# Attention stage: Q and K projections moved from fp32 to split float32r operands, with the pair loop regrouped by batch

A Trainium2 kernel in raw Bass, reviewed for correctness before it was run.

## The reference

~~~python
import numpy as np
import jax
import jax.numpy as jnp
def _softmax(x, axis=-1):
    return jax.nn.softmax(x, axis=axis)
def _gelu(x):
    return jax.nn.gelu(x, approximate=True)
def _silu(x):
    return jax.nn.silu(x)
def _sigmoid(x):
    return jax.nn.sigmoid(x)
def _layernorm(x, axis=-1, eps=1e-05):
    m = jnp.mean(x, axis=axis, keepdims=True)
    v = jnp.var(x, axis=axis, keepdims=True)
    return (x - m) / jnp.sqrt(v + eps)
def _scatter_add(tgt, idx, src, axis=0):
    return tgt.at[idx].add(src)
def _segment_sum(src, seg, n):
    return jax.ops.segment_sum(src, seg, n)
kernel_name = 'mk_seq_postln_d1_jaxref_r4_9e87a6'
def setup_inputs(seed: int=0):
    np.random.seed(seed)
    _w = jnp.asarray
    def _L0_attn_setup():
        import jax, jax.numpy as jnp
        import numpy as np
        B, T, C = (64, 64, 256)
        N_HEAD, HEAD_SIZE, KV_RANK = (16, 64, 128)
        BLOCK_SIZE = 64
        key = jax.random.key(seed)
        ks = jax.random.split(key, 5)
        HD = N_HEAD * HEAD_SIZE
        def init(k, shape):
            fan_in = shape[0]
            bound = 1.0 / np.sqrt(fan_in)
            return jax.random.uniform(k, shape, jnp.float32, -bound, bound)
        return {'x': jax.random.normal(ks[0], (B, T, C), jnp.float32), 'w_kv_down': init(ks[1], (C, KV_RANK)), 'w_kv_up': init(ks[2], (KV_RANK, 2 * HD)), 'w_q': init(ks[3], (C, HD)), 'w_out': init(ks[4], (HD, C))}
    _L0_attn_in = _L0_attn_setup()
    def _L0_ffn_setup():
        import jax, jax.numpy as jnp
        import numpy as np
        DIM = 256
        NUM_EXPERTS = 8
        HIDDEN = 1024
        CAP_FACTOR = 2.0
        B, S = (4, 512)
        key = jax.random.key(seed)
        ks = jax.random.split(key, 6)
        scale_r = 1.0 / np.sqrt(DIM)
        scale_1 = 1.0 / np.sqrt(DIM)
        scale_2 = 1.0 / np.sqrt(HIDDEN)
        return {'x': jax.random.normal(ks[0], (B, S, DIM), dtype=jnp.float32), 'router_w': jax.random.uniform(ks[1], (NUM_EXPERTS, DIM), jnp.float32, -scale_r, scale_r), 'w1': jax.random.uniform(ks[2], (NUM_EXPERTS, DIM, HIDDEN), jnp.float32, -scale_1, scale_1), 'b1': jax.random.uniform(ks[3], (NUM_EXPERTS, HIDDEN), jnp.float32, -scale_1, scale_1), 'w2': jax.random.uniform(ks[4], (NUM_EXPERTS, HIDDEN, DIM), jnp.float32, -scale_2, scale_2), 'b2': jax.random.uniform(ks[5], (NUM_EXPERTS, DIM), jnp.float32, -scale_2, scale_2)}
    _L0_ffn_in = _L0_ffn_setup()
    _d = {'L0_attn_x': _L0_attn_in['x'], 'L0_attn_w_kv_down': _L0_attn_in['w_kv_down'], 'L0_attn_w_kv_up': _L0_attn_in['w_kv_up'], 'L0_attn_w_q': _L0_attn_in['w_q'], 'L0_attn_w_out': _L0_attn_in['w_out'], 'L0_ffn_router_w': _L0_ffn_in['router_w'], 'L0_ffn_w1': _L0_ffn_in['w1'], 'L0_ffn_b1': _L0_ffn_in['b1'], 'L0_ffn_w2': _L0_ffn_in['w2'], 'L0_ffn_b2': _L0_ffn_in['b2']}
    _x0 = _d['L0_attn_x']
    _d['L0_attn_x'] = jax.random.normal(jax.random.fold_in(jax.random.key(seed), 1), (8, 1024, 256), dtype=_x0.dtype)
    del _x0
    return _d
def reference(L0_attn_x, L0_attn_w_kv_down, L0_attn_w_kv_up, L0_attn_w_q, L0_attn_w_out, L0_ffn_router_w, L0_ffn_w1, L0_ffn_b1, L0_ffn_w2, L0_ffn_b2):
    def _L0_attn_ref(x, w_kv_down, w_kv_up, w_q, w_out):
        import jax, jax.numpy as jnp
        import numpy as np
        B, T, C = (64, 64, 256)
        N_HEAD, HEAD_SIZE, KV_RANK = (16, 64, 128)
        BLOCK_SIZE = 64
        Bx, Tx, Cx = x.shape
        HD = N_HEAD * HEAD_SIZE
        latent_kv = x @ w_kv_down
        kv = latent_kv @ w_kv_up
        k, v = (kv[..., :HD], kv[..., HD:])
        k = k.reshape(Bx, Tx, N_HEAD, HEAD_SIZE)
        v = v.reshape(Bx, Tx, N_HEAD, HEAD_SIZE)
        q = (x @ w_q).reshape(Bx, Tx, N_HEAD, HEAD_SIZE)
        scale = HEAD_SIZE ** (-0.5)
        att = jnp.einsum('bqhd,bkhd->bhqk', q, k) * scale
        causal = jnp.tril(jnp.ones((Tx, Tx), dtype=bool))
        att = jnp.where(causal, att, -jnp.inf)
        att = jax.nn.softmax(att, axis=-1)
        y = jnp.einsum('bhqk,bkhd->bqhd', att, v)
        y = y.reshape(Bx, Tx, HD)
        return y @ w_out
    def _L0_ffn_ref(x, router_w, w1, b1, w2, b2):
        import jax, jax.numpy as jnp
        import numpy as np
        DIM = 256
        NUM_EXPERTS = 8
        HIDDEN = 1024
        CAP_FACTOR = 2.0
        B, S = (4, 512)
        Bz, Sz, Dz = x.shape
        E = router_w.shape[0]
        capacity = max(1, int(Sz * CAP_FACTOR / E) + 1)
        scores = jax.nn.softmax(jnp.einsum('bsd,ed->bse', x, router_w), axis=-1)
        scores_t = jnp.swapaxes(scores, 1, 2)
        gate_vals, sel_idx = jax.lax.top_k(scores_t, capacity)
        b_idx = jnp.arange(Bz)[:, None, None]
        tokens = x[b_idx, sel_idx]
        h = jnp.einsum('becd,edh->bech', tokens, w1) + b1[None, :, None, :]
        h = jax.nn.gelu(h, approximate=False)
        y = jnp.einsum('bech,ehd->becd', h, w2) + b2[None, :, None, :]
        gated = y * gate_vals[..., None]
        out = jnp.zeros_like(x).at[b_idx, sel_idx].add(gated)
        return out
    x = L0_attn_x
    x = _layernorm(x + _L0_attn_ref(x, L0_attn_w_kv_down, L0_attn_w_kv_up, L0_attn_w_q, L0_attn_w_out), axis=-1)
    x = _layernorm(x + _L0_ffn_ref(x, L0_ffn_router_w, L0_ffn_w1, L0_ffn_b1, L0_ffn_w2, L0_ffn_b2), axis=-1)
    return x
_drawn_inputs = setup_inputs
def setup_inputs(seed=0):
    import zlib
    import numpy as np
    out = dict(_drawn_inputs(seed))
    spreads = {}
    factors = {'L0_attn_w_kv_down': 3.317,
     'L0_attn_w_kv_up': 3.225,
     'L0_attn_w_q': 8.0,
     'L0_attn_w_out': 3.342,
     'L0_ffn_b1': 8.0,
     'L0_ffn_b2': 8.0}
    for name, (base, spread) in spreads.items():
        noise = np.random.default_rng([zlib.crc32(name.encode()), seed]).standard_normal(out[name].shape)
        drawn = base * np.exp(spread * noise) if base else spread * noise
        out[name] = jnp.asarray(drawn.astype(out[name].dtype))
    for name, factor in factors.items():
        out[name] = (out[name] * factor).astype(out[name].dtype)
    return out
~~~

## The kernel before

This version passed the check below.

Parts that the change does not touch are left out, as marked.

~~~python
from contextlib import ExitStack
from types import SimpleNamespace
import numpy as np
import concourse.bass as bass
from concourse import mybir
F32 = mybir.dt.float32
F32R = mybir.dt.float32r
BF16 = mybir.dt.bfloat16
I32 = mybir.dt.int32
U32 = mybir.dt.uint32
ALU = mybir.AluOpType
ACT = mybir.ActivationFunctionType
AX = mybir.AxisListType
P = 128
B, T, C = 8, 1024, 256
NTOK = B * T
NH, HS, RANK = 16, 64, 128
HD = NH * HS
NPAIR = NH // 2
SCALE = HS ** -0.5
NE, HID = 8, 1024
CAP = int(T * 2.0 / NE) + 1
FULL = CAP // P
LEFT = FULL * P
ROUNDS = -(-CAP // 8)
EPS = 1e-5
KC = C // P
MASKED = -1e37
HALF = 512
QT = T // P
BH = B * NE
def latent_stage(nc, x_t, w_down, lat_d):
    XB = 4
    with ExitStack() as ctx:
        sb = lambda n, s, d=F32: ctx.enter_context(nc.sbuf_tensor(n, s, d))
        sem = lambda n: ctx.enter_context(nc.semaphore(n))
# ... lines 37 to 39 left out
        ps = [ctx.enter_context(nc.psum_tensor(f"a_ps{u}", [P, T], F32)) for u in range(2)]
# ... lines 41 to 45 left out
        def _(sp):
            def load_x(b, v):
                sp.dma_start(xt[v][:], x_t.rearrange("(k p) (b t) -> p k b t", p=P, t=T)[:, :, bass.ds(b, 1), :]
                             .rearrange("p k o t -> p k (o t)")).then_inc(x_in[v], 16)
            sp.dma_start(wd[:], w_down.rearrange("(k p) r -> p k r", p=P)).then_inc(w_in, 16)
            for v in range(XB):
                load_x(v, v)
            with sp.Fori(1, B // XB) as i:
                for v in range(XB):
                    b = XB * i + v
                    sp.wait_ge(lat_done, b - XB + 2)
                    load_x(b, v)
        @block.tensor
        def _(pe):
            for signal in (lat_done, lat_copied, *lat_out):
                pe.sem_inc(signal, 1)
            pe.wait_ge(w_in, 16)
            with pe.Fori(0, B // XB) as i:
                for v in range(XB):
                    b = XB * i + v
                    pe.wait_ge(x_in[v], 16 * i + 16)
                    if v >= 2:
                        pe.wait_ge(lat_copied, b)
                    else:
                        pe.wait_ge(lat_copied, XB * i + 1)
                    for c in range(T // HALF):
                        for k in range(KC):
                            mm = pe.matmul(ps[v % 2][:, c * HALF:(c + 1) * HALF], wd[:, k, :],
                                           xt[v][:, k, c * HALF:(c + 1) * HALF], start=(k == 0), stop=(k == KC - 1))
                    mm.then_inc(lat_done, 1)
        @block.scalar
        def _(act):
            with act.Fori(0, B // XB) as i:
                for v in range(XB):
                    b, u = XB * i + v, v % 2
                    act.wait_ge(lat_done, b + 2)
                    act.wait_ge(lat_out[u], 16 * (XB // 2 * i + v // 2) + 1)
                    act.activation(lat[u][:], ps[u][:], ACT.Copy).then_inc(lat_copied, 1)
                    act.wait_ge(lat_copied, b + 2)
                    act.dma_start(lat_d[bass.ds(b, 1), :, :].rearrange("o p t -> p (o t)"),
                                  lat[u][:]).then_inc(lat_out[u], 16)
            for u in range(2):
                act.wait_ge(lat_out[u], 16 * (B // 2) + 1)
def attention_stage(nc, x_t, w_q, w_k, w_v, lat_d, y_d):
    NPAIRS = B * NPAIR
    CH = 24
    Q_AT, K_AT, V_AT = (12, 15), (2, 5), (8, 10)
    with ExitStack() as ctx:
        sb = lambda n, s, d=F32: ctx.enter_context(nc.sbuf_tensor(n, s, d))
        pb = lambda n, s, d=F32: ctx.enter_context(nc.psum_tensor(n, s, d))
        sem = lambda n: ctx.enter_context(nc.semaphore(n))
        ident = sb("ident", [P, P])
        ident_b = sb("ident_b", [P, P], BF16)
        mask_b = sb("mask_b", [P, P], BF16)
        xt = sb("b_xt", [P, KC, T])
        lat = sb("b_lat", [P, T])
        wq = [sb(f"wq{u}", [P, KC, P]) for u in range(2)]
        wk = [sb(f"wk{u}", [P, P]) for u in range(2)]
        wv = [sb(f"wv{u}", [P, P]) for u in range(2)]
        q_hl = [[sb(f"q_hl{u}{h}", [P, T], F32R) for h in range(2)] for u in range(2)]
        k_hh = [[sb(f"k_hh{u}{h}", [P, T], F32R) for h in range(2)] for u in range(2)]
        k_lo = [sb(f"k_lo{u}", [P, T], F32R) for u in range(2)]
        v = [sb(f"v{u}", [P, QT, P]) for u in range(2)]
        prob = [sb(f"prob{i}", [P, T]) for i in range(4)]
        prob_t = [sb(f"prob_t{g}", [P, 2, 4 * (g + 1), HALF]) for g in range(2)]
        neg_max = sb("neg_max", [P, 4])
        total = sb("total", [P, 4])
# ... lines 113 to 116 left out
        o_ps = pb("o_ps", [P, HALF])
        j_ps = pb("j_ps", [P, HALF])
        passed = sem("b_passed")
        const_ready, x_in, lat_in = sem("const_ready"), sem("b_x_in"), sem("b_lat_in")
        w_in = [sem(f"b_w_in{u}") for u in range(2)]
        scores_done, max_done, exp_done, inv_done, norm_done = (
            sem(n) for n in ("scores_done", "max_done", "exp_done", "inv_done", "norm_done"))
        turned = sem("turned")
        copied = [sem("copied_a"), sem("copied_d")]
        pv_done = [sem(f"pv_done{g}") for g in range(2)]
        y_copied = sem("y_copied")
        y_out = [sem(f"y_out{g}") for g in range(2)]
        proj_done, high_done, low_done, v_copied, k_doubled = (
            sem(n) for n in ("proj_done", "high_done", "low_done", "v_copied", "k_doubled"))
        block = ctx.enter_context(nc.Block())
        def step(s):
            return s // 8, 4 * (s // 8) + s % 8 // 2, s % 2
        def chunks(s):
            g, q, _ = step(s)
            return [((s if g == 0 else 8 + 2 * (s - 8)) + c, 4 * c, min(4, q + 1 - 4 * c)) for c in range(g + 1)]
        def halves(c):
            return slice(c * HALF, (c + 1) * HALF)
        def over_pairs(eng, first, slots):
            first()
            slots(0, 0, 0, 2)
            with eng.Fori(0, NPAIRS // 2 - 1) as i:
                for u in range(2):
                    slots(2 * i + u, u, 1, 2)
                    slots(2 * i + u + 1, 1 - u, 0, 1)
            slots(NPAIRS - 2, 0, 1, 1)
            slots(NPAIRS - 1, 1, 0, 0)
            slots(NPAIRS - 1, 1, 1, 0)
        @block.gpsimd
        def _(pool):
            for free in (*pv_done, y_copied, *y_out):
                pool.sem_inc(free, 1)
            pool.memset(ident[:], 0.0).then_inc(const_ready, 1)
            pool.wait_ge(const_ready, 1)
            pool.affine_select(out=ident[:], in_=ident[:], compare_op=ALU.not_equal, fill=1.0, base=0,
                               pattern=[[-1, P]], channel_multiplier=1).then_inc(const_ready, 1)
            pool.wait_ge(const_ready, 2)
            pool.tensor_copy(ident_b[:], ident[:]).then_inc(const_ready, 1)
            pool.memset(mask_b[:], 0.0).then_inc(const_ready, 1)
            pool.wait_ge(const_ready, 4)
            pool.affine_select(out=mask_b[:], in_=mask_b[:], compare_op=ALU.is_ge, fill=MASKED, base=0,
                               pattern=[[-1, P]], channel_multiplier=1).then_inc(const_ready, 1)
            def norm(n, s):
                q = step(s % 16)[1]
                pr = prob[s % 4][:, 0:(q + 1) * P]
                pool.wait_ge(inv_done, 16 * n + s + 1)
                pool.sem_inc(passed, 1)
                pool.tensor_scalar(pr, pr, inv[:, s % 4:s % 4 + 1], 1.0, ALU.mult, ALU.mult).then_inc(norm_done, 1)
            def first():
                norm(0, 0)
                norm(0, 1)
            def slots(n, u, g, after):
                for s in range(8 * g, 8 * g + 8):
                    if s < 14 or after:
                        norm(n, s + 2)
            over_pairs(pool, first, slots)
        @block.sync
        def _(sp):
            xt_v = x_t.rearrange("(k p) (b t) -> p k b t", p=P, t=T)
            def load_weights(m, u):
                sp.dma_start(wq[u][:], w_q.rearrange("(k p) (m c) -> p k m c", p=P, c=P)[:, :, bass.ds(m, 1), :]
                             .rearrange("p k o c -> p k (o c)")).then_inc(w_in[u], 16)
                sp.dma_start(wk[u][:], w_k[:, bass.ds(m * P, P)]).then_inc(w_in[u], 16)
                sp.dma_start(wv[u][:], w_v[:, bass.ds(m * P, P)]).then_inc(w_in[u], 16)
            def load_x(b):
                sp.dma_start(xt[:], xt_v[:, :, bass.ds(b, 1), :].rearrange("p k o t -> p k (o t)")).then_inc(x_in, 16)
            def load_latent(b):
                sp.dma_start(lat[:], lat_d[bass.ds(b, 1), :, :].rearrange("o p t -> p (o t)")).then_inc(lat_in, 16)
            def store_y(b, m, g):
                sp.wait_ge(y_copied, 2 * (NPAIR * b + m) + g + 2)
                sp.sem_inc(passed, 1)
                sp.dma_start(y_d[bass.ds(2 * b + g, 1), :, bass.ds(m, 1), :].rearrange("o p m c -> p (o m c)"),
                             y[g][:]).then_inc(y_out[g], 16)
            def double_keys(n, u):
                sp.wait_ge(high_done, 8 * n + 8)
                for h in range(2):
                    own, other = slice(64 * h, 64 * h + 64), slice(64 - 64 * h, 128 - 64 * h)
                    sp.dma_start(k_hh[u][h][other, :].bitcast(F32), k_hh[u][h][own, :].bitcast(F32)).then_inc(k_doubled, 16)
            def turn(b, m, u, weights=True, keys=True, reload=True):
                n = NPAIR * b + m
                if reload and m_is(m, NPAIR - 2):
                    sp.wait_ge(proj_done, 6 * n + 12)
                    sp.sem_inc(passed, 1)
                    load_latent(b + 1)
                store_y(b, m, 0)
                if weights:
                    sp.wait_ge(proj_done, 6 * n + 12)
                    sp.sem_inc(passed, 1)
                    load_weights((m + 3) & (NPAIR - 1), 1 - u)
                if reload and m_is(m, NPAIR - 3):
                    sp.wait_ge(proj_done, 6 * n + 14)
                    sp.sem_inc(passed, 1)
                    load_x(b + 1)
                if keys:
                    double_keys(n + 2, u)
                store_y(b, m, 1)
            def m_is(m, value):
                return isinstance(m, int) and m == value
            load_x(0)
            load_weights(0, 0)
            load_latent(0)
            load_weights(1, 1)
            double_keys(0, 0)
            sp.wait_ge(proj_done, 6)
            load_weights(2, 0)
            double_keys(1, 1)
            with sp.Fori(0, B - 1) as b:
                with sp.Fori(0, 2) as j:
                    for u in range(2):
                        turn(b, 2 * j + u, u)
# ... lines 231 to 234 left out
            for g in range(2):
                sp.wait_ge(y_out[g], 16 * NPAIRS + 1)
        @block.tensor
        def _(pe):
# ... lines 239 to 259 left out
            def pv(n, u, g, tiles):
                if 0 in tiles:
                    done = 4 if g == 0 else CH // 2
                    pe.wait_ge(copied[0], CH // 2 * n + done)
                    pe.wait_ge(copied[1], CH // 2 * n + done)
                    pe.wait_ge(v_copied, 2 * n + 2)
                    pe.wait_ge(y_copied, 2 * n + g + 1)
                for k in tiles:
                    off = max(0, k - 4 * g) * P
                    for h in range(2):
                        mm = pe.matmul(o_ps[64 * h:64 * h + 64, off:HALF], v[u][:, k, 64 * h:64 * h + 64],
                                       prob_t[g][:, h, k, off:HALF], start=(k == 0), stop=(k == 4 * g + 3),
                                       skip_group_check=True)
                if 4 * g + 3 in tiles:
                    mm.then_inc(pv_done[g], 1)
            def project_q(n, u, c):
                if c == 0:
                    pe.wait_ge(w_in[u], 48 * (n >> 1) + 48)
                    pe.wait_ge(x_in, 16 * (n >> 3) + 16)
                    if not (isinstance(n, int) and n == 0):
                        pe.wait_ge(v_copied, 2 * n)
                else:
                    pe.wait_ge(low_done, 4 * n + 1)
                for k in range(KC):
                    mm = pe.matmul(j_ps[:], wq[u][:, k, :], xt[:, k, halves(c)], start=(k == 0), stop=(k == KC - 1))
                mm.then_inc(proj_done, 1)
            def project_k(n, u, c):
                if c == 0:
                    pe.wait_ge(lat_in, 16 * (n >> 3) + 16)
                pe.wait_ge(low_done, 4 * n + 2 + c)
                pe.matmul(j_ps[:], wk[u][:], lat[:, halves(c)], start=True, stop=True).then_inc(proj_done, 1)
            def project_v(n, u, c):
                if c == 0:
                    pe.wait_ge(low_done, 4 * n + 4)
                else:
                    pe.wait_ge(v_copied, 2 * n + 1)
                for j in range(4):
                    k = 4 * c + j
                    mm = pe.matmul(j_ps[:, j * P:(j + 1) * P], lat[:, k * P:(k + 1) * P], wv[u][:],
                                   start=True, stop=True)
                mm.then_inc(proj_done, 1)
            def keys_ready(n):
                pe.wait_ge(low_done, 4 * n + 4)
# ... lines 303 to 311 left out
                keys_ready(0)
                scores(0, 0, 0)
                scores(0, 0, 1)
                pe.wait_ge(exp_done, 1)
                scores(0, 0, 2)
                for c in range(2):
                    project_q(1, 1, c)
            values_0 = {9: [0], 11: [1], 13: [2], 14: [3]}
            values_1 = {0: [0], 1: [1], 2: [2], 3: [3], 4: [4], 6: [5, 6, 7]}
            def slots(n, u, g, after):
                first = isinstance(n, int) and n == 0
                for s in range(8 * g, 8 * g + 8):
                    if s + 3 < 16:
                        pe.wait_ge(exp_done, 16 * n + s + 2)
                        scores(n, u, s + 3)
                    elif after:
                        if s == 13:
                            keys_ready(n + 1)
                        pe.wait_ge(exp_done, 16 * n + s + 2)
                        scores(n + 1, 1 - u, s + 3 - 16)
                    turn(n, s)
                    if s in Q_AT and after >= 2:
                        project_q(n + 2, u, Q_AT.index(s))
                    if s in K_AT and after:
                        project_k(n + 1, 1 - u, K_AT.index(s))
                    if s in V_AT and after:
# ... lines 338 to 345 left out
        def _(act):
# ... lines 347 to 352 left out
            def high(n, u, i):
                act.wait_ge(proj_done, 6 * n + i + 1)
                dst = q_hl[u] if i < 2 else k_hh[u]
                for h in range(2):
                    r = slice(64 * h, 64 * h + 64)
                    act.activation(dst[h][r, halves(i % 2)], j_ps[r, :], ACT.Copy,
                                   scale=SCALE if i < 2 else 1.0).then_inc(high_done, 1)
            def copy_v(n, u, c):
                act.wait_ge(proj_done, 6 * n + 5 + c)
                act.activation(v[u][:, 4 * c:4 * c + 4, :], j_ps[:].rearrange("p (j c) -> p j c", c=P),
                               ACT.Copy).then_inc(v_copied, 1)
            def first():
                for i in range(4):
                    high(0, 0, i)
                for c in range(2):
                    copy_v(0, 0, c)
                exp(0, 0)
                exp(0, 1)
                high(1, 1, 0)
            def slots(n, u, g, after):
                for s in range(8 * g, 8 * g + 8):
                    _, q, h = step(s)
                    if s < 14 or after:
                        exp(n, s + 2)
                    if s - 1 in Q_AT and after >= 2:
                        high(n + 2, u, Q_AT.index(s - 1))
                    if s == 0 and after:
                        high(n + 1, 1 - u, 1)
                    if s - 1 in K_AT and after:
                        high(n + 1, 1 - u, 2 + K_AT.index(s - 1))
                    if s - 1 in V_AT and after:
                        copy_v(n + 1, 1 - u, V_AT.index(s - 1))
                    for k, b0, count in chunks(s):
                        if k % 2 == 0:
                            act.wait_ge(turned, CH * n + k + 1)
                            act.wait_ge(pv_done[g], n + 1)
                            act.activation(prob_t[g][:, h, b0:b0 + count, q % 4 * P:(q % 4 + 1) * P],
                                           t_ps[0][:, 0:count * P].rearrange("p (j c) -> p j c", c=P),
                                           ACT.Copy).then_inc(copied[0], 1)
            over_pairs(act, first, slots)
        @block.vector
        def _(dve):
            def maximum(n, s):
                q = step(s % 16)[1]
                dve.wait_ge(scores_done, 16 * n + s + 1)
                dve.tensor_reduce(neg_max[:, s % 4:s % 4 + 1], s_ps[s % 2][:, 0:(q + 1) * P], AX.X, ALU.max,
                                  negate=True).then_inc(max_done, 1)
            def invert(n, s):
                dve.wait_ge(exp_done, 16 * n + s + 1)
                dve.reciprocal(inv[:, s % 4:s % 4 + 1], total[:, s % 4:s % 4 + 1]).then_inc(inv_done, 1)
            def low(n, u, i):
                for h in range(2):
                    dve.wait_ge(high_done, 8 * n + 2 * i + h + 1)
                    r, other = slice(64 * h, 64 * h + 64), slice(64 - 64 * h, 128 - 64 * h)
                    if i < 2:
                        ins = dve.scalar_tensor_tensor(out=q_hl[u][h][other, halves(i)], in0=j_ps[r, :], scalar=SCALE,
                                                       in1=q_hl[u][h][r, halves(i)].bitcast(F32), op0=ALU.mult,
                                                       op1=ALU.subtract)
                    else:
                        ins = dve.tensor_tensor(k_lo[u][r, halves(i - 2)], j_ps[r, :],
                                                k_hh[u][h][r, halves(i - 2)].bitcast(F32), ALU.subtract)
                ins.then_inc(low_done, 1)
            def copy_y(n, g):
                dve.wait_ge(pv_done[g], n + 2)
                dve.wait_ge(y_out[g], 16 * n + 1)
                dve.tensor_copy(y[g][:], o_ps[:]).then_inc(y_copied, 1)
            def first():
                for i in range(4):
                    low(0, 0, i)
                maximum(0, 0)
                maximum(0, 1)
                invert(0, 0)
                maximum(0, 2)
                invert(0, 1)
                low(1, 1, 0)
            def slots(n, u, g, after):
                first = isinstance(n, int) and n == 0
                for s in range(8 * g, 8 * g + 8):
                    _, q, h = step(s)
                    if s < 13 or after:
                        maximum(n, s + 3)
                    if s < 14 or after:
                        invert(n, s + 2)
                    for k, b0, count in chunks(s):
                        if k % 2 == 1:
                            dve.wait_ge(turned, CH * n + k + 1)
                            dve.wait_ge(pv_done[g], n + 1)
                            dve.tensor_copy(prob_t[g][:, h, b0:b0 + count, q % 4 * P:(q % 4 + 1) * P],
                                            t_ps[1][:, 0:count * P].rearrange("p (j c) -> p j c", c=P)
                                            ).then_inc(copied[1], 1)
                    if s - 1 in Q_AT and after >= 2:
                        low(n + 2, u, Q_AT.index(s - 1))
                    if s == 0 and after:
                        low(n + 1, 1 - u, 1)
                    if s - 1 in K_AT and after:
                        low(n + 1, 1 - u, 2 + K_AT.index(s - 1))
                    if s == 7 and not first:
                        copy_y(n - 1, 1)
                    if s == 15:
                        copy_y(n, 0)
            over_pairs(dve, first, slots)
            copy_y(NPAIRS - 1, 1)
def output_stage(nc, x, w_out, router_t, y_d, x1_d, acc_d, prob_all):
    G = NTOK // HALF
    MQ = 2
    NQ = NPAIR // MQ
    with ExitStack() as ctx:
        sb = lambda n, s, d=F32: ctx.enter_context(nc.sbuf_tensor(n, s, d))
        pb = lambda n, s, d=F32: ctx.enter_context(nc.psum_tensor(n, s, d))
        sem = lambda n: ctx.enter_context(nc.semaphore(n))
# ... lines 463 to 496 left out
        rows = lambda d, i: d.rearrange("(g j p) c -> g p j c", p=P, j=4)[bass.ds(i, 1), :, :, :].rearrange(
            "o p j c -> p (o j) c")
        def over_groups(eng, turn):
            for h in range(2):
                turn(0, h, True, False)
# ... lines 502 to 507 left out
        def _(sp):
            def load_y(n, u):
                sp.dma_start(yt[u][:], y_d[bass.ds(n, 1), :, :, :].rearrange("o p m c -> p (o m) c")
                             ).then_inc(y_in[u], 16)
            def load_x(n, u):
                sp.dma_start(xin[u][:], rows(x, n)).then_inc(xx_in[u], 16)
            sp.dma_start(wo[:], w_out.rearrange("(m p) c -> p m c", p=P)).then_inc(w_in, 16)
            for u in range(2):
                load_y(u, u)
# ... lines 517 to 547 left out
        def _(pe):
# ... lines 549 to 582 left out
            pe.wait_ge(const_ready, 3)
            pe.wait_ge(w_low, 2)
            project(0, 0, True)
            over_groups(pe, turn)
        @block.scalar
        def _(act):
            def high(n, u, parts, first=False):
                if 0 in parts:
                    act.wait_ge(y_in[u], 16 * (n >> 1) + 16)
                    if not first:
                        act.wait_ge(z_done, 4 * n - 4)
                for c in parts:
                    ms = slice(c * MQ, (c + 1) * MQ)
                    act.activation(yt_hi[u][:, ms, :], yt[u][:, ms, :], ACT.Copy).then_inc(y_high, 1)
            def exps(n, u):
                act.wait_ge(sub_done, n + 1)
                act.activation(e[u][:], logit[u][:], ACT.Exp).then_inc(exp_done, 1)
            def turn(b, h, first, last):
# ... lines 601 to 607 left out
                for k in range(KC):
                    act.wait_ge(turned, 2 * n + k + 1)
                    act.activation(x1t[h][:, k, :], t_ps[k][:], ACT.Copy).then_inc(t_copied, 1)
            act.wait_ge(w_in, 16)
            for c in range(2):
                ms = slice(c * NPAIR // 2, (c + 1) * NPAIR // 2)
                act.activation(wo_hi[:, ms, :], wo[:, ms, :], ACT.Copy).then_inc(w_high, 1)
            for u in range(2):
                high(u, u, range(NQ), True)
# ... lines 617 to 619 left out
        def _(dve):
            def low(n, u, parts):
                for c in parts:
                    dve.wait_ge(y_high, NQ * n + c + 1)
                    ms = slice(c * MQ, (c + 1) * MQ)
                    dve.tensor_tensor(yt_lo[u][:, ms, :], yt[u][:, ms, :], yt_hi[u][:, ms, :].bitcast(F32),
                                      ALU.subtract).then_inc(y_low, 1)
            def measure(n, u):
                dve.wait_ge(xx_in[u], 16 * (n >> 1) + 16)
# ... lines 629 to 649 left out
            def logits(n, u):
# ... lines 651 to 653 left out
                dve.tensor_tensor(logit[u][:], r_ps[:], top[u][:].unsqueeze(2).broadcast_to([P, 4, NE]),
                                  ALU.subtract).then_inc(sub_done, 1)
            def probabilities(b, h):
                n, u = 2 * b + h, h
# ... lines 658 to 678 left out
            for c in range(2):
                dve.wait_ge(w_high, c + 1)
                ms = slice(c * NPAIR // 2, (c + 1) * NPAIR // 2)
                dve.tensor_tensor(wo_lo[:, ms, :], wo[:, ms, :], wo_hi[:, ms, :].bitcast(F32),
                                  ALU.subtract).then_inc(w_low, 1)
            for u in range(2):
                low(u, u, range(NQ))
# ... lines 686 to 688 left out
def load_expert(sp, W, w1, w2, n):
    sp.dma_start(W.w1_raw[:].rearrange("p (k h) -> p k h", h=HID),
                 w1[bass.ds(n, 1)].rearrange("o (k p) h -> p (o k) h", p=P)).then_inc(W.raw_in, 16)
    sp.dma_start(W.w2_raw[:].rearrange("p (k c) -> p k c", c=C),
                 w2[bass.ds(n, 1)].rearrange("o (k p) c -> p (o k) c", p=P)).then_inc(W.raw_in, 16)
def quarter(W, u, c):
    cols = slice(c % 2 * HID, (c % 2 + 1) * HID)
    return tuple(w[:, cols] for w in ((W.w1_raw, W.w1_hi[u], W.w1_lo[u]) if c < 2 else
                                      (W.w2_raw, W.w2_hi[u], W.w2_lo[u])))
def choose_stage(nc, w1, w2, W, prob_all, idx_all, gate_all, idx_left, gate_left):
    with ExitStack() as ctx:
        sb = lambda n, s, d=F32: ctx.enter_context(nc.sbuf_tensor(n, s, d))
        pb = lambda n, s, d=F32: ctx.enter_context(nc.psum_tensor(n, s, d))
        sem = lambda n: ctx.enter_context(nc.semaphore(n))
# ... lines 703 to 731 left out
        def _(pool):
# ... lines 733 to 740 left out
            for c in range(4):
                whole, high, low = quarter(W, 0, c)
                pool.wait_ge(W.w_high, c + 1)
                pool.tensor_tensor(low, whole, high.bitcast(F32), ALU.subtract).then_inc(W.w_low, 1)
        @block.tensor
        def _(pe):
# ... lines 747 to 763 left out
            pe.wait_ge(second_copied, 1)
            pe.matmul(r_ps[:], flip[:], second[:], start=True, stop=True).then_inc(flipped, 1)
        @block.scalar
        def _(act):
            act.wait_ge(W.raw_in, 32)
            for c in range(4):
                whole, high, _ = quarter(W, 0, c)
                act.activation(high, whole, ACT.Copy).then_inc(W.w_high, 1)
            act.wait_ge(base_ready, 4)
            act.wait_ge(found, ROUNDS)
            act.activation(inds[:], places[:], ACT.Identity, bias=base[:, 0:1]).then_inc(kept_i, 1)
            act.wait_ge(second_turned, 1)
            act.activation(second[:], b_ps[:], ACT.Copy).then_inc(second_copied, 1)
        @block.vector
        def _(dve):
# ... lines 779 to 803 left out
            dve.tensor_tensor(keep_left[:], vals[0:BH, 0:1], far[:, 1:2], ALU.is_ge).then_inc(left_step, 1)
            dve.tensor_tensor(step_left[:], inds[0:BH, 0:1], far[:, 0:1], ALU.subtract).then_inc(left_step, 1)
            dve.wait_ge(left_step, 2)
            dve.tensor_tensor(step_left[:], step_left[:], keep_left[:], ALU.mult).then_inc(left_step, 1)
# ... lines 808 to 814 left out
            dve.tensor_tensor(keep[:], first[:, 1, :], r_ps[:, 1, :], ALU.is_ge).then_inc(merge_step, 1)
            dve.tensor_tensor(step[:], first[:, 0, :], r_ps[:, 0, :], ALU.subtract).then_inc(merge_step, 1)
            dve.wait_ge(merge_step, 2)
            dve.tensor_tensor(step[:], step[:], keep[:], ALU.mult).then_inc(merge_step, 1)
# ... lines 819 to 830 left out
def expert_stage(nc, w1, b1, w2, b2, W, x1_d, acc_d, idx_all, gate_all, idx_left, gate_left):
    NG = B // 2
    UNITS = NG + 1
    HC = HID // P
    YT = 4 * NG + 1
    HB = 4
    RB = 4
    with ExitStack() as ctx:
        sb = lambda n, s, d=F32: ctx.enter_context(nc.sbuf_tensor(n, s, d))
        pb = lambda n, s, d=F32: ctx.enter_context(nc.psum_tensor(n, s, d))
        sem = lambda n: ctx.enter_context(nc.semaphore("e_" + n))
# ... lines 842 to 878 left out
        def buf(u, g):
            return (u * UNITS + g) % 2
        def landed(eng, g, n):
            if not (isinstance(n, int) and n == 0):
                eng.wait_ge(put[g], (64 if g < NG else 16) * n)
        def over_experts(eng, unit):
            for u in range(2):
                for g in range(UNITS):
# ... lines 887 to 895 left out
        def _(sp):
# ... lines 897 to 900 left out
            def expert(n, u):
                sp.wait_ge(W.w_low, 4 * n + 8)
                sp.sem_inc(passed, 1)
                load_expert(sp, W, w1, w2, n + 2)
# ... lines 905 to 908 left out
            load_biases(1, 1)
            sp.wait_ge(W.w_low, 4)
            load_expert(sp, W, w1, w2, 1)
            with sp.Fori(0, NE // 2 - 1) as i:
# ... lines 913 to 915 left out
        def _(pool):
# ... lines 917 to 933 left out
            def scatter(n, u, g):
                pool.wait_ge(g_done, YT * n + 4 * g + (4 if g < NG else 1) + 1)
                for o in range(UNITS):
                    if o == g or g == NG or o == NG:
                        landed(pool, o, n)
                pool.sem_inc(passed, 1)
                for q, b, f, rows in tiles(g):
                    pool.indirect_dma_start(out=acc_d,
                                            out_offset=bass.IndirectOffsetOnAxis(ap=rows_of(u, b, f), axis=0),
                                            in_=yg[buf(u, g)][0:rows, q, :], in_offset=None, bounds_check=NTOK - 1,
                                            compute_op=ALU.add).then_inc(put[g], 16)
            def weights_low(n, u, c):
                whole, high, low = quarter(W, u, c)
                pool.wait_ge(W.w_high, 4 * n + c + 1)
                pool.tensor_tensor(low, whole, high.bitcast(F32), ALU.subtract).then_inc(W.w_low, 1)
            def unit(n, u, g, last):
                ahead = later(n, u, g, 2, last)
# ... lines 951 to 962 left out
        def _(pe):
# ... lines 964 to 966 left out
            LOOP = [16 * sum(len(tiles(g)) for u in range(2) for g in range(UNITS) if buf(u, g) == v) for v in range(2)]
# ... lines 968 to 976 left out
            def hidden(n, u, g):
                N = width(g)
                if g == 0:
                    pe.wait_ge(W.w_low, 4 * n + 4)
                pe.wait_ge(t_low, 2 * UNITS * n + 2 * g + 2)
                for m in range(HC):
# ... lines 983 to 1013 left out
        def _(act):
            def weights_high(n, u, c):
                whole, high, _ = quarter(W, u, c)
                if c == 0:
                    act.wait_ge(W.raw_in, 32 * n + 32)
                act.activation(high, whole, ACT.Copy).then_inc(W.w_high, 1)
            def tokens_high(n, u, g):
                N = width(g)
                for k in range(KC):
                    act.wait_ge(turned, 2 * UNITS * n + 2 * g + k + 1)
                    act.activation(tok_hi[:, k, 0:N], t_ps[k][:, 0:N], ACT.Copy).then_inc(t_high, 1)
            def gated(n, u, g):
                for q, b, f, rows in tiles(g):
# ... lines 1027 to 1030 left out
                    s = gtl[u][:, 0:1] if b is None else gate[u][:, f, b:b + 1]
                    act.activation(yg[buf(u, g)][0:rows, q, :], yb[0:rows, q, :], ACT.Copy, scale=s).then_inc(g_done, 1)
            def unit(n, u, g, last):
                N = width(g)
# ... lines 1035 to 1053 left out
        def _(dve):
            def make_lists(n, u):
                dve.tensor_copy(idx[u][:], idx_all[:, :, :, bass.ds(n, 1)].rearrange("p f b o -> p f (b o)")
                                ).then_inc(lists, 1)
                dve.tensor_copy(gate[u][:], gate_all[:, :, :, bass.ds(n, 1)].rearrange("p f b o -> p f (b o)")
                                ).then_inc(lists, 1)
                dve.tensor_copy(idl[u][:], idx_left[:, bass.ds(n, 1)]).then_inc(lists, 1)
                dve.tensor_copy(gtl[u][:], gate_left[:, bass.ds(n, 1)]).then_inc(lists, 1)
            def tokens_low(n, u, g):
                N = width(g)
                for k in range(KC):
                    dve.wait_ge(t_high, 2 * UNITS * n + 2 * g + k + 1)
                    dve.tensor_tensor(tok_lo[:, k, 0:N], t_ps[k][:, 0:N], tok_hi[:, k, 0:N].bitcast(F32),
                                      ALU.subtract).then_inc(t_low, 1)
            def unit(n, u, g, last):
                N = width(g)
                base = HC * UNITS * n + HC * g
                def low(m):
                    dve.wait_ge(h_high, base + m + 1)
                    dve.tensor_tensor(hid_lo[:, m, 0:N], raw[m % RB][:, 0:N], hid_hi[:, m, 0:N].bitcast(F32),
                                      ALU.subtract).then_inc(h_low, 1)
                for m in range(HC):
                    dve.wait_ge(gelu_done, base + m + 1 + HB)
# ... lines 1077 to 1089 left out
                for q, _, _, rows in tiles(g):
                    dve.wait_ge(y_done, YT * n + 4 * g + min(q // 2 * 2 + 2, len(tiles(g))))
                    dve.wait_ge(g_done, YT * n + 4 * g + 1)
                    dve.tensor_tensor(yb[0:rows, q, :], y_ps[q // 2][0:rows, q % 2, :], b2s[u][0:rows, :],
# ... lines 1094 to 1097 left out
def final_stage(nc, acc_d, out):
    G = NTOK // HALF
    BUFS = 4
    with ExitStack() as ctx:
        sb = lambda n, s, d=F32: ctx.enter_context(nc.sbuf_tensor(n, s, d))
        sem = lambda n: ctx.enter_context(nc.semaphore(n))
# ... lines 1104 to 1177 left out
def post_ln_attention_moe(nc, x, x_t, w_down, w_k, w_v, w_q, w_out, router_t, w1, b1, w2, b2, out):
    lat_d = nc.dram_tensor("lat_d", (B, P, T), F32).ap()
    y_d = nc.dram_tensor("y_d", (2 * B, P, NPAIR, HALF), F32).ap()
    x1_d = nc.dram_tensor("x1_d", (NTOK, C), F32).ap()
    acc_d = nc.dram_tensor("acc_d", (NTOK, C), F32).ap()
    with ExitStack() as ctx:
        sb = lambda n, s, d=F32: ctx.enter_context(nc.sbuf_tensor(n, s, d))
        sem = lambda n: ctx.enter_context(nc.semaphore(n))
# ... lines 1186 to 1193 left out
        W = SimpleNamespace(
# ... lines 1195 to 1203 left out
def kernel(**inputs):
# ... lines 1205 to 1225 left out
    for name, value in laid.items():
        arrays[name] = np.ascontiguousarray(value)
        args.append(nc.dram_tensor(name, arrays[name].shape, mybir.dt.from_np(arrays[name].dtype),
                                   kind="ExternalInput").ap())
    out = nc.dram_tensor("out", (NTOK, C), F32, kind="ExternalOutput").ap()
# ... lines 1231 to 1234 left out
~~~

## The change

The Q and K projections stop using plain fp32 matmuls and use three float32r products instead: high·high, high·low and low·high. ScalarE rounds the input, the latent and the packed `wqk` weights to a high part. VectorE or GpSimd subtracts to get the low part, once per batch for `xt` and `lat` and once per head pair for weights. `over_pairs` now loops over batches with eight head pairs unrolled, so that the per-batch splits can sit at fixed slots. Because `xt` is free once it has been split, its reload moves earlier; the latent stage's PSUM wait is written as one expression.

~~~diff
--- before.py
+++ after.py
@@ -63,12 +63,9 @@
             with pe.Fori(0, B // XB) as i:
                 for v in range(XB):
                     b = XB * i + v
                     pe.wait_ge(x_in[v], 16 * i + 16)
-                    if v >= 2:
-                        pe.wait_ge(lat_copied, b)
-                    else:
-                        pe.wait_ge(lat_copied, XB * i + 1)
+                    pe.wait_ge(lat_copied, b if v else b + 1)
                     for c in range(T // HALF):
                         for k in range(KC):
                             mm = pe.matmul(ps[v % 2][:, c * HALF:(c + 1) * HALF], wd[:, k, :],
                                            xt[v][:, k, c * HALF:(c + 1) * HALF], start=(k == 0), stop=(k == KC - 1))
@@ -98,10 +95,15 @@
         ident_b = sb("ident_b", [P, P], BF16)
         mask_b = sb("mask_b", [P, P], BF16)
         xt = sb("b_xt", [P, KC, T])
         lat = sb("b_lat", [P, T])
-        wq = [sb(f"wq{u}", [P, KC, P]) for u in range(2)]
-        wk = [sb(f"wk{u}", [P, P]) for u in range(2)]
+        xt_hi = sb("b_xt_hi", [P, KC, T], F32R)
+        xt_lo = sb("b_xt_lo", [P, KC, T], F32R)
+        lat_hi = sb("b_lat_hi", [P, T], F32R)
+        lat_lo = sb("b_lat_lo", [P, T], F32R)
+        wqk = [sb(f"wqk{u}", [P, KC + 1, P]) for u in range(2)]
+        wqk_hi = [sb(f"wqk_hi{u}", [P, KC + 1, P], F32R) for u in range(2)]
+        wqk_lo = [sb(f"wqk_lo{u}", [P, KC + 1, P], F32R) for u in range(2)]
         wv = [sb(f"wv{u}", [P, P]) for u in range(2)]
         q_hl = [[sb(f"q_hl{u}{h}", [P, T], F32R) for h in range(2)] for u in range(2)]
         k_hh = [[sb(f"k_hh{u}{h}", [P, T], F32R) for h in range(2)] for u in range(2)]
         k_lo = [sb(f"k_lo{u}", [P, T], F32R) for u in range(2)]
@@ -125,8 +127,10 @@
         copied = [sem("copied_a"), sem("copied_d")]
         pv_done = [sem(f"pv_done{g}") for g in range(2)]
         y_copied = sem("y_copied")
         y_out = [sem(f"y_out{g}") for g in range(2)]
+        x_high, x_low, l_high, l_low, w_high, w_low = (
+            sem("b_" + n) for n in ("x_high", "x_low", "l_high", "l_low", "w_high", "w_low"))
         proj_done, high_done, low_done, v_copied, k_doubled = (
             sem(n) for n in ("proj_done", "high_done", "low_done", "v_copied", "k_doubled"))
         block = ctx.enter_context(nc.Block())
         def step(s):
@@ -138,15 +142,24 @@
             return slice(c * HALF, (c + 1) * HALF)
         def over_pairs(eng, first, slots):
             first()
             slots(0, 0, 0, 2)
-            with eng.Fori(0, NPAIRS // 2 - 1) as i:
-                for u in range(2):
-                    slots(2 * i + u, u, 1, 2)
-                    slots(2 * i + u + 1, 1 - u, 0, 1)
-            slots(NPAIRS - 2, 0, 1, 1)
-            slots(NPAIRS - 1, 1, 0, 0)
-            slots(NPAIRS - 1, 1, 1, 0)
+            with eng.Fori(0, B - 1) as b:
+                for m in range(NPAIR):
+                    slots(NPAIR * b + m, m, 1, 2)
+                    slots(NPAIR * b + m + 1, (m + 1) % NPAIR, 0, 2)
+            for n in range(NPAIRS - NPAIR, NPAIRS):
+                after = min(2, NPAIRS - 1 - n)
+                if n % NPAIR:
+                    slots(n, n % NPAIR, 0, after)
+                slots(n, n % NPAIR, 1, after)
+        X_SPLIT = [(NPAIR - 2, s) for s in (0, 2, 4, 6)]
+        L_SPLIT = [(NPAIR - 2, s) for s in (14, 15)]
+        W_SPLIT = 4
+        def x_piece(i):
+            return i // 2, halves(i % 2)
+        def last_batch(n):
+            return isinstance(n, int) and n >= NPAIRS - NPAIR
         @block.gpsimd
         def _(pool):
             for free in (*pv_done, y_copied, *y_out):
                 pool.sem_inc(free, 1)
@@ -165,23 +178,32 @@
                 pr = prob[s % 4][:, 0:(q + 1) * P]
                 pool.wait_ge(inv_done, 16 * n + s + 1)
                 pool.sem_inc(passed, 1)
                 pool.tensor_scalar(pr, pr, inv[:, s % 4:s % 4 + 1], 1.0, ALU.mult, ALU.mult).then_inc(norm_done, 1)
+            def weights_low(n, u):
+                pool.wait_ge(w_high, n + 1)
+                pool.sem_inc(passed, 1)
+                pool.tensor_tensor(wqk_lo[u][:], wqk[u][:], wqk_hi[u][:].bitcast(F32), ALU.subtract).then_inc(w_low, 1)
             def first():
+                weights_low(0, 0)
+                weights_low(1, 1)
                 norm(0, 0)
                 norm(0, 1)
-            def slots(n, u, g, after):
+            def slots(n, m, g, after):
+                u = m % 2
                 for s in range(8 * g, 8 * g + 8):
                     if s < 14 or after:
                         norm(n, s + 2)
+                    if s == W_SPLIT and after >= 2:
+                        weights_low(n + 2, u)
             over_pairs(pool, first, slots)
         @block.sync
         def _(sp):
             xt_v = x_t.rearrange("(k p) (b t) -> p k b t", p=P, t=T)
             def load_weights(m, u):
-                sp.dma_start(wq[u][:], w_q.rearrange("(k p) (m c) -> p k m c", p=P, c=P)[:, :, bass.ds(m, 1), :]
-                             .rearrange("p k o c -> p k (o c)")).then_inc(w_in[u], 16)
-                sp.dma_start(wk[u][:], w_k[:, bass.ds(m * P, P)]).then_inc(w_in[u], 16)
+                sp.dma_start(wqk[u][:, 0:KC, :], w_q.rearrange("(k p) (m c) -> p k m c", p=P, c=P)[
+                    :, :, bass.ds(m, 1), :].rearrange("p k o c -> p k (o c)")).then_inc(w_in[u], 16)
+                sp.dma_start(wqk[u][:, KC, :], w_k[:, bass.ds(m * P, P)]).then_inc(w_in[u], 16)
                 sp.dma_start(wv[u][:], w_v[:, bass.ds(m * P, P)]).then_inc(w_in[u], 16)
             def load_x(b):
                 sp.dma_start(xt[:], xt_v[:, :, bass.ds(b, 1), :].rearrange("p k o t -> p k (o t)")).then_inc(x_in, 16)
             def load_latent(b):
@@ -197,8 +219,12 @@
                     own, other = slice(64 * h, 64 * h + 64), slice(64 - 64 * h, 128 - 64 * h)
                     sp.dma_start(k_hh[u][h][other, :].bitcast(F32), k_hh[u][h][own, :].bitcast(F32)).then_inc(k_doubled, 16)
             def turn(b, m, u, weights=True, keys=True, reload=True):
                 n = NPAIR * b + m
+                if reload and m_is(m, NPAIR - 4):
+                    sp.wait_ge(x_low, 4 * b + 4)
+                    sp.sem_inc(passed, 1)
+                    load_x(b + 1)
                 if reload and m_is(m, NPAIR - 2):
                     sp.wait_ge(proj_done, 6 * n + 12)
                     sp.sem_inc(passed, 1)
                     load_latent(b + 1)
@@ -206,12 +232,8 @@
                 if weights:
                     sp.wait_ge(proj_done, 6 * n + 12)
                     sp.sem_inc(passed, 1)
                     load_weights((m + 3) & (NPAIR - 1), 1 - u)
-                if reload and m_is(m, NPAIR - 3):
-                    sp.wait_ge(proj_done, 6 * n + 14)
-                    sp.sem_inc(passed, 1)
-                    load_x(b + 1)
                 if keys:
                     double_keys(n + 2, u)
                 store_y(b, m, 1)
             def m_is(m, value):
@@ -273,24 +295,31 @@
                 if 4 * g + 3 in tiles:
                     mm.then_inc(pv_done[g], 1)
             def project_q(n, u, c):
                 if c == 0:
-                    pe.wait_ge(w_in[u], 48 * (n >> 1) + 48)
-                    pe.wait_ge(x_in, 16 * (n >> 3) + 16)
+                    pe.wait_ge(w_low, n + 1)
+                    pe.wait_ge(x_low, 4 * (n >> 3) + 4)
                     if not (isinstance(n, int) and n == 0):
                         pe.wait_ge(v_copied, 2 * n)
                 else:
                     pe.wait_ge(low_done, 4 * n + 1)
                 for k in range(KC):
-                    mm = pe.matmul(j_ps[:], wq[u][:, k, :], xt[:, k, halves(c)], start=(k == 0), stop=(k == KC - 1))
+                    pe.matmul(j_ps[:], wqk_hi[u][:, k, :], xt_hi[:, k, halves(c)], start=(k == 0), stop=False)
+                    pe.matmul(j_ps[:], wqk_hi[u][:, k, :], xt_lo[:, k, halves(c)], start=False, stop=False)
+                    mm = pe.matmul(j_ps[:], wqk_lo[u][:, k, :], xt_hi[:, k, halves(c)], start=False, stop=(k == KC - 1))
                 mm.then_inc(proj_done, 1)
             def project_k(n, u, c):
                 if c == 0:
-                    pe.wait_ge(lat_in, 16 * (n >> 3) + 16)
+                    pe.wait_ge(l_low, 2 * (n >> 3) + 2)
                 pe.wait_ge(low_done, 4 * n + 2 + c)
-                pe.matmul(j_ps[:], wk[u][:], lat[:, halves(c)], start=True, stop=True).then_inc(proj_done, 1)
+                pe.matmul(j_ps[:], wqk_hi[u][:, KC, :], lat_hi[:, halves(c)], start=True, stop=False)
+                pe.matmul(j_ps[:], wqk_hi[u][:, KC, :], lat_lo[:, halves(c)], start=False, stop=False)
+                pe.matmul(j_ps[:], wqk_lo[u][:, KC, :], lat_hi[:, halves(c)], start=False, stop=True
+                          ).then_inc(proj_done, 1)
             def project_v(n, u, c):
                 if c == 0:
+                    pe.wait_ge(w_in[u], 48 * (n >> 1) + 48)
+                    pe.wait_ge(lat_in, 16 * (n >> 3) + 16)
                     pe.wait_ge(low_done, 4 * n + 4)
                 else:
                     pe.wait_ge(v_copied, 2 * n + 1)
                 for j in range(4):
@@ -317,9 +346,10 @@
                 for c in range(2):
                     project_q(1, 1, c)
             values_0 = {9: [0], 11: [1], 13: [2], 14: [3]}
             values_1 = {0: [0], 1: [1], 2: [2], 3: [3], 4: [4], 6: [5, 6, 7]}
-            def slots(n, u, g, after):
+            def slots(n, m, g, after):
+                u = m % 2
                 first = isinstance(n, int) and n == 0
                 for s in range(8 * g, 8 * g + 8):
                     if s + 3 < 16:
                         pe.wait_ge(exp_done, 16 * n + s + 2)
@@ -360,21 +390,51 @@
             def copy_v(n, u, c):
                 act.wait_ge(proj_done, 6 * n + 5 + c)
                 act.activation(v[u][:, 4 * c:4 * c + 4, :], j_ps[:].rearrange("p (j c) -> p j c", c=P),
                                ACT.Copy).then_inc(v_copied, 1)
+            def weights_high(n, u):
+                act.wait_ge(w_in[u], 48 * (n >> 1) + 48)
+                if not (isinstance(n, int) and n < 2):
+                    act.wait_ge(proj_done, 6 * n - 8)
+                act.activation(wqk_hi[u][:], wqk[u][:], ACT.Copy).then_inc(w_high, 1)
+            def x_split(b, i):
+                k, cols = x_piece(i)
+                if i == 0:
+                    act.wait_ge(x_in, 16 * b + 16)
+                    if not (isinstance(b, int) and b == 0):
+                        act.wait_ge(proj_done, 6 * NPAIR * b - 4)
+                act.activation(xt_hi[:, k, cols], xt[:, k, cols], ACT.Copy).then_inc(x_high, 1)
+            def l_split(b, i):
+                act.wait_ge(lat_in, 16 * b + 16)
+                if not (isinstance(b, int) and b == 0):
+                    act.wait_ge(proj_done, 6 * NPAIR * b - 2)
+                act.activation(lat_hi[:, halves(i)], lat[:, halves(i)], ACT.Copy).then_inc(l_high, 1)
             def first():
+                weights_high(0, 0)
+                for i in range(4):
+                    x_split(0, i)
+                for i in range(2):
+                    l_split(0, i)
+                weights_high(1, 1)
                 for i in range(4):
                     high(0, 0, i)
                 for c in range(2):
                     copy_v(0, 0, c)
                 exp(0, 0)
                 exp(0, 1)
                 high(1, 1, 0)
-            def slots(n, u, g, after):
+            def slots(n, m, g, after):
+                u = m % 2
                 for s in range(8 * g, 8 * g + 8):
                     _, q, h = step(s)
                     if s < 14 or after:
                         exp(n, s + 2)
+                    if (m, s) in X_SPLIT and not last_batch(n):
+                        x_split((n >> 3) + 1, X_SPLIT.index((m, s)))
+                    if (m, s) in L_SPLIT and not last_batch(n):
+                        l_split((n >> 3) + 1, L_SPLIT.index((m, s)))
+                    if s == W_SPLIT and after >= 2:
+                        weights_high(n + 2, u)
                     if s - 1 in Q_AT and after >= 2:
                         high(n + 2, u, Q_AT.index(s - 1))
                     if s == 0 and after:
                         high(n + 1, 1 - u, 1)
@@ -415,18 +475,32 @@
             def copy_y(n, g):
                 dve.wait_ge(pv_done[g], n + 2)
                 dve.wait_ge(y_out[g], 16 * n + 1)
                 dve.tensor_copy(y[g][:], o_ps[:]).then_inc(y_copied, 1)
+            def x_split(b, i):
+                k, cols = x_piece(i)
+                dve.wait_ge(x_high, 4 * b + i + 1)
+                dve.tensor_tensor(xt_lo[:, k, cols], xt[:, k, cols], xt_hi[:, k, cols].bitcast(F32), ALU.subtract
+                                  ).then_inc(x_low, 1)
+            def l_split(b, i):
+                dve.wait_ge(l_high, 2 * b + i + 1)
+                dve.tensor_tensor(lat_lo[:, halves(i)], lat[:, halves(i)], lat_hi[:, halves(i)].bitcast(F32),
+                                  ALU.subtract).then_inc(l_low, 1)
             def first():
+                for i in range(4):
+                    x_split(0, i)
+                for i in range(2):
+                    l_split(0, i)
                 for i in range(4):
                     low(0, 0, i)
                 maximum(0, 0)
                 maximum(0, 1)
                 invert(0, 0)
                 maximum(0, 2)
                 invert(0, 1)
                 low(1, 1, 0)
-            def slots(n, u, g, after):
+            def slots(n, m, g, after):
+                u = m % 2
                 first = isinstance(n, int) and n == 0
                 for s in range(8 * g, 8 * g + 8):
                     _, q, h = step(s)
                     if s < 13 or after:
@@ -439,8 +513,12 @@
                             dve.wait_ge(pv_done[g], n + 1)
                             dve.tensor_copy(prob_t[g][:, h, b0:b0 + count, q % 4 * P:(q % 4 + 1) * P],
                                             t_ps[1][:, 0:count * P].rearrange("p (j c) -> p j c", c=P)
                                             ).then_inc(copied[1], 1)
+                    if (m, s) in X_SPLIT and not last_batch(n):
+                        x_split((n >> 3) + 1, X_SPLIT.index((m, s)))
+                    if (m, s) in L_SPLIT and not last_batch(n):
+                        l_split((n >> 3) + 1, L_SPLIT.index((m, s)))
                     if s - 1 in Q_AT and after >= 2:
                         low(n + 2, u, Q_AT.index(s - 1))
                     if s == 0 and after:
                         low(n + 1, 1 - u, 1)
~~~

## The check

The check is the build for the chip, then a run in the instruction-level simulator with its race detector on. The run must end, and the outputs must be finite and agree with the reference within bounds. The ways it can end:

A. it passes
B. a data race: two accesses to the same memory (SBUF, PSUM or DRAM) that nothing orders, a PSUM bank conflict among them
C. a semaphore race: a wait that different increments can meet, or an increment or clear that is not ordered with a wait and can change what the wait sees
D. deadlock or hang: instructions wait on each other for ever, whether the build finds the cycle, the simulator stops, or the run times out
E. NaN or inf turns up in an output or on the way
F. wrong values: finite, but they differ from the reference by more than the check allows
G. a read of memory that was never written or still holds another tile's data, or an access out of bounds
H. the build refuses the kernel: no space, an operand or instruction that the hardware rules do not allow, or a check of the builder such as low-precision accumulation
I. the chip stops the program with an error

## The review, before the run

**Latent wait.** `b if v else b + 1` gives 4i+1, 4i+1, 4i+2, 4i+3 for v = 0..3. The two old branches gave the same values, so nothing changes.

**Loop coverage.** After `first`, `slots(0, 0, 0, 2)` runs pair 0, g=0. The loop runs (8b+m, g=1) and (8b+m+1, g=0) for b = 0..6, which ends at (56, g=0). The tail skips g=0 only when `n % NPAIR` is 0, then finishes 56..63 with `after` 2 up to 61, then 1, then 0. Every slot occurs once, and the parity `m % 2` equals that of n. Passing `after=2` to g=0 newly enables only `W_SPLIT`, because the `>= 2` Q work sits at slots 12, 13 and 15.

**xt, xt_hi, xt_lo.**
- The reload at m=4 waits `x_low >= 4*b+4`. All four VectorE reads are then done, and each followed ScalarE's read through `x_high`. PE no longer reads `xt`.
- m=4 must be a Python int for `m_is`. The nested `Fori(0, 2)` covers m=0..3, and the old code already needed an int at m=5, so the hidden lines should unroll 4..7.
- Overwriting `xt_hi` waits `6*NPAIR*b - 4`. For batch b+1 this is 48b+44, the second Q chunk of pair 8b+7, the last reader.
- `xt_lo` inherits that order through `x_high`.
- The splits run at pair 8b+6, slots 0..6. The first consumer is `project_q(8b+8)` at slot 12, waiting on `x_low` 4(b+1)+4.

**lat, lat_hi, lat_lo.**
- The reload waits `6*n + 12` at m=6, the last V projection of the batch.
- The split waits 48b+46, the last K chunk of pair 8b+7.
- `project_k(8b+8)` comes in pair 8b+7, slot 2, after the splits at slots 14 and 15.
- `project_v` still reads `lat` and has gained its own `lat_in` and `w_in` waits.

**Weights.**
- Turn n loads pair n+3 after proj_done 6n+12, so every projection of pair n+1 in that slot is done. Those needed `w_low` n+2, hence both ScalarE's and GpSimd's reads of `wqk`.
- `weights_high(n+2)` waits 6(n+2)−8 = 6n+4, the last K chunk of pair n, which is the last PE reader of `wqk_hi[u]` and `wqk_lo[u]`.
- GpSimd's earlier read of `wqk_hi` is ordered through `w_low`, PE and `proj_done`.
- `w_in` reaches 48 per load, so its thresholds are full counts. `w_high` and `w_low` advance once per pair, 64 in all.

**Deadlock.**
- ScalarE at pair n, slot 4 needs the weights for n+2. SP issues them in turn n−1, after `store_y(n-1, 0)`, which VectorE releases at slot 15 of pair n−1. Nothing in pair n is required.
- ScalarE at pair 8b+6, slot 0 needs the Q chunk from pair 8b+5, slot 15, which PE issues without waiting for that ScalarE slot.
- At slots 14 and 15, `lat_in` depends on the V projection at slot 10 and on SP leaving turn 5, released by slot 7.
- VectorE waits for `l_high` after its own transposed-probability copies. Those need only ScalarE's exps and copies from earlier slots.
- In `first`, the x, lat and two weight loads are all issued before SP blocks.

**PSUM.** `j_ps` keeps its handoffs. Each group has one `start=True` and one `stop=True`, issued back to back, so no second start clears its bits.

**Space.** The stage holds about 167,000 bytes per partition, against roughly 208 KiB usable according to the Trainium skill's SBUF page. The expert weights W, about 80 KiB, cannot be live here: the earlier version would already have overflowed.

**Initialisation and dtypes.** Two DMAs fill all of `wqk`, and `x_piece` covers both k and both halves. The float32r writes and bitcast subtractions copy patterns used elsewhere in the kernel.

**Numerics.** Only low·low and the rounding of the low part are dropped. That matches the precision of the split score matmuls. Scores are large with `w_q` scaled by 8, and expert choice is discrete, so a near tie could flip. This is a small risk.

**Least trusted place.** The batch-boundary splits at pair 8b+6, where five engines meet; every threshold there works out.

Chances: A 88%, B 3%, C 1%, D 3%, E 0.5%, F 2.5%, G 0.5%, H 1.4%, I 0.1%.

Forecast: A.

## The result

The version passed the check.

## Which parts matter

Each of these was run through the same check:

- the change without its part at lines 321 to 372 (from `def slots(n, u, g, after):`) of the kernel before: was refused by the build ("IndexError: list index out of range /   line 372, in _: over_pairs(pe, first, slots) /   line 149, in over_pairs: slots(NPAIR * b + m + 1, (m + 1) % NPAIR, 0, 2)")

## Why

The run settles that the version passes. The reasons below are traced in the code; apart from the one run named last, no variant was run.

**Projection count.** Inside pair n, PE issues K of n+1 at slots 2 and 5, V of n+1 at slots 8 and 10, and Q of n+2 at slots 12 and 15. `proj_done` therefore reaches 6n+2 after Q of pair n, 6n+4 after K and 6n+6 after V. Every new wait on `proj_done` uses this count.

**`xt_hi` and `xt_lo`.** The split for the next batch runs at pair 8b+6, slots 0 to 6. ScalarE first waits on `proj_done, 6 * NPAIR * b - 4` with the next batch's index, which is 48b+44. That is the last Q chunk of pair 8b+7, issued at slot 15 of pair 8b+5. VectorE then waits on `x_high`, so its write to `xt_lo` is ordered as well. A wait one lower would still be ordered by the code as printed: the first piece writes columns that this chunk does not read, and ScalarE's `high` at slot 0 waits for 48b+44 before the next piece (not run).

**`lat_hi` and `lat_lo`.** The wait is 48b+46, the last K chunk of pair 8b+7, issued at slot 5 of pair 8b+6. The split stands at slots 14 and 15, and its first reader at slot 2 of the next pair.

**Place of the latent reload.** In turn 6, `load_latent(b + 1)` stands before `store_y(b, m, 0)`. In VectorE's code `l_split` (slot 14) comes before `copy_y(n, 0)` (slot 15). If the reload stood after the store, SP would wait for the slot-15 copy. VectorE would be held before it, at slot 14, waiting for `l_high`. ScalarE would wait for `lat_in`, which SP had not yet started. The three would wait for ever (not run).

**Weights.** Target pair n+2 is split at slot 4 of pair n. ScalarE waits for 6(n+2)−8 = 6n+4, the last K chunk of pair n, which is the last reader of that parity's split weights. GpSimd's earlier read of `wqk_hi` is closed by `w_low`, which PE awaited before the projections that raised `proj_done`. The raw `wqk` and `wv` are reloaded only after 6n+12 in turn n, when pair n+1's projections are complete.

**The `after` argument.** Slot 4 belongs to g=0. The old loop called g=0 with `after` 1, and the new one passes 2. With 1, the guard `after >= 2` would skip both `weights_high` and `weights_low`, and PE would wait on `w_low` without end (not run). With 2, two splits in `first` and those from pairs 0 to 61 make 64, one per pair.

**PSUM and numbers.** Each Q or K chunk still has one `start` and one `stop`, with its products back to back in `j_ps`. Three products keep all but low times low and the rounding of the low parts. The bounds were met; by what margin is not shown.

**The one part left out.** `over_pairs` now passes m, from 0 to 7, where it used to pass a parity. The part left out runs from PE's `def slots` to ScalarE's, so ScalarE's split helpers and their calls in `first` went with it. PE's block is built before ScalarE's, and the build stopped there with "IndexError: list index out of range" under line 149, `slots(NPAIR * b + m + 1, (m + 1) % NPAIR, 0, 2)`. The second call of the m=0 trip passes 1, which still fits. The second call of the m=1 trip passes 2, and the buffer lists have two entries. This shows that `u = m % 2` is needed in PE's `slots`; it says nothing of ScalarE's lines or of the waits.

**Not settled.** No run lowers a threshold or moves a split, so which waits are strictly needed is not measured. The reload at m=4 needs m to be a Python int, in lines left out. The pass supports that, since otherwise `x_in` would not rise for batch 1.

## On a chip

No run shown was on a chip, so speed and the margin of the float32r sums there stay open. The Trainium skill's page on SBUF says a VectorE instruction with two SBUF inputs and a GpSimd instruction that reads SBUF block one another on a shared port. The new `weights_low` on GpSimd and the new subtractions on VectorE are such a pair (from the code), which bears on time and not on results.

## The review in hindsight

The forecast was right. What decided it was numbering `proj_done` per pair and checking each new overwrite against the last reader: 48b+44 for `xt_hi`, 48b+46 for `lat_hi`, 6n+4 for the weights. It also closed the `after=2` question by seeing that, of the work guarded by `after >= 2`, only `W_SPLIT` lies in the first half of a pair.

One step was thinner than the rest. "At slots 14 and 15, `lat_in` depends on the V projection at slot 10 and on SP leaving turn 5" is true, but it does not say why SP need not pass turn 6's own `store_y(b, m, 0)` first. That store needs VectorE's slot 15, behind the very split that waits. The printed order in `turn`, with the reload above the store, closes it.

The review noted the parity of `m % 2` but did not check engine by engine that every `slots` had taken the new argument. The extra run stopped on this in PE's `slots`. PE, GpSimd, ScalarE and VectorE all carry `u = m % 2` in the diff.

## What to carry to other kernels

When a shared loop driver changes the meaning of an argument, check every engine's callback: here, in the extra run, PE's callback left on the old meaning indexed past a two-entry list and stopped the build. When operands gain derived copies, number the completion semaphore in issue order and check each overwrite of a copy against its last reader. When a split is put at a fixed slot, follow the load it waits for back through the issuing queue, and check that nothing ahead of that load needs a later slot.
